# A change to a kernel

A Trainium2 kernel in raw Bass. Each change is traced through the code before it is run; then its result is given, and at the end why.

## The inputs

From the reference program:

~~~python
kernel_name = 'mk_seq_postln_d1_jaxref_r8_218c4b'
~~~

The reference program's inputs, by name, type and shape:

~~~text
L0_attn_x: float32 [16, 256, 128]
L0_attn_ln0_w: float32 [128]
L0_attn_ln0_b: float32 [128]
L0_attn_ln1_w: float32 [128]
L0_attn_ln1_b: float32 [128]
L0_attn_ln2_w: float32 [128]
L0_attn_ln2_b: float32 [128]
L0_attn_time_decay: float32 [128]
L0_attn_time_first: float32 [128]
L0_attn_tmk: float32 [128]
L0_attn_tmv: float32 [128]
L0_attn_tmr: float32 [128]
L0_attn_Wk: float32 [128, 128]
L0_attn_Wv: float32 [128, 128]
L0_attn_Wr: float32 [128, 128]
L0_attn_Wo: float32 [128, 128]
L0_attn_cmk: float32 [128]
L0_attn_cmr: float32 [128]
L0_attn_Wfk: float32 [512, 128]
L0_attn_Wfr: float32 [128, 128]
L0_attn_Wfv: float32 [128, 512]
L0_ffn_Ws1: float32 [128, 512]
L0_ffn_bs1: float32 [512]
L0_ffn_Ws2: float32 [256, 128]
L0_ffn_bs2: float32 [128]
L0_ffn_We1: float32 [12, 128, 768]
L0_ffn_be1: float32 [12, 768]
L0_ffn_We2: float32 [12, 384, 128]
L0_ffn_be2: float32 [12, 128]
L0_ffn_Wr: float32 [128, 12]
L0_ffn_br: float32 [12]
~~~

## The kernel

This version passes the check below. Parts that the changes do not touch are left out, as marked.

~~~python
import concourse.bass as bass
from concourse import mybir
from contextlib import ExitStack
def build(nc, x, out, vecs, rows, sqw, wfk, wfv, wrt, ws1, ws2, we1, we2, be1, be2, bs2):
    F32, BF16 = mybir.dt.float32, mybir.dt.bfloat16
    I32, U32 = mybir.dt.int32, mybir.dt.uint32
    ALU = mybir.AluOpType
    ACT = mybir.ActivationFunctionType
    AX = mybir.AxisListType
    ds = bass.ds
    B, T, C = x.shape
    P = 128
    N = B * T
    NT = N // P
    CT = 4
    CH = NT // CT
    W = CT * P
    SQ = W // T
    E = we1.shape[0]
    HR = we2.shape[1]
    HK = HR // P
    H1 = 2 * HR
    HF = wfk.shape[1] // P
# ... lines 24 to 30 left out
    EPS, NEG, TAU = 1e-5, -1e38, 1.5
# ... lines 32 to 41 left out
    with ctx:
        def sb(name, shape, dt=F32):
            return ctx.enter_context(nc.sbuf_tensor(name, shape, dt))
# ... lines 45 to 54 left out
        sq_sb = sb("sq_sb", [P, 5, C])
# ... lines 56 to 58 left out
        wfv_sb = sb("wfv_sb", [P, HF, C])
# ... lines 60 to 64 left out
        LN1W, LN1B, LN2W, LN2B, DECAY, FIRST, TMK, TMV, TMR, CMK, CMR, BS1 = range(12)
        NB = (E * C + C) // P
        braw = sb("braw", [P, NB])
        bleft = sb("bleft", [P, NB])
        bleft2 = sb("bleft2", [P, NB])
        bpart = [sb(f"bpart{n}", [P, NB], BF16) for n in range(3)]
        B2 = E * C // P
        be1_sb = sb("be1_sb", [E, H1])
        ones_row = sb("ones_row", [1, E])
        of_expert = sb("of_expert", [E, TILES])
        tile_bias = sb("tile_bias", [P, H1 // P, TILES])
# ... lines 76 to 82 stand in the diff
        ones_bf = sb("ones_bf", [P, P], BF16)
        upper = sb("upper", [P, P], BF16)
        lane_i = sb("lane_i", [P, P], I32)
        lane_bf = sb("lane_bf", [P, P], BF16)
        lane_f = sb("lane_f", [P, P])
        part_i = sb("part_i", [P, 1], I32)
        part_f = sb("part_f", [P, 1])
        left_i = sb("left_i", [P, NJ], I32)
# ... lines 91 to 96 left out
        half = sb("half", [P, CT])
        eps4 = sb("eps4", [P, CT])
        minus4 = sb("minus4", [P, CT])
        wait_here = sb("wait_here", [1, 1])
        lg = sb("lg", [P, NT, E])
        block_buffers = ExitStack()
        def tmp(name, shape, dt=F32):
            return block_buffers.enter_context(nc.sbuf_tensor(name, shape, dt))
# ... lines 105 to 111 stand in the diff
        z0w = tmp("z0w", [P, CT, C])
# ... lines 113 to 129 stand in the diff
        x1c = tmp("x1c", [P, CT, C])
        z2 = tmp("z2", [P, CT, C])
        h2T = tmp("h2T", [P, SQ, T + 1])
        d2 = tmp("d2", [P, SQ, T])
        xk2 = tmp("xk2", [P, W])
        kf = tmp("kf", [P, HF, W])
        th2 = tmp("th2", [P, W])
        x2c = tmp("x2c", [P, W])
        s13 = tmp("s13", [P, CT, C])
        x3c = tmp("x3c", [P, CT, C])
        xnc = tmp("xnc", [P, CT, C])
        xnTc = tmp("xnTc", [P, W])
# ... lines 142 to 180 left out
        gsh = sb("gsh", [P, HS, W])
        ash = sb("ash", [P, HS, W])
# ... lines 183 to 193 left out
        before = scratch("before", [1, TILES, E])
# ... lines 195 to 204 left out
        fst = [sb(f"fst{m}", [P, CT, 6]) for m in range(2)]
        fmv = [sb(f"fmv{m}", [P, CT, 2]) for m in range(2)]
        fve = [sb(f"fve{m}", [P, CT]) for m in range(2)]
        fne = [sb(f"fne{m}", [P, CT]) for m in range(2)]
        frs = [sb(f"frs{m}", [P, CT]) for m in range(2)]
        fnm = [sb(f"fnm{m}", [P, CT]) for m in range(2)]
        banks = [ctx.enter_context(nc.psum_tensor(f"bank{i}", [P, 512], F32)) for i in range(8)]
        pk, pv, pr, pT, pf0, pf1, pkv, po = banks
# ... lines 213 to 221 stand in the diff
            s[n] = sem(n)
        first_block = ExitStack()
        block = first_block.enter_context(nc.Block())
        @block.sync
        def _(sp):
            sp.dma_start(x_all[:, 0:CT, :], x_v[:, 0:CT, :]).then_inc(s["x_loaded"], 16)
            sp.dma_start(rows_sb[:, :], rows.partition_broadcast(P)).then_inc(s["w_loaded"], 16)
            sp.dma_start(v_sb[:, :], vecs).then_inc(s["w_loaded"], 16)
            sp.dma_start(sq_sb[:, :, :], sqw.rearrange("s p c -> p s c")).then_inc(s["w_loaded"], 16)
            sp.dma_start(wfk_sb[:, :], wfk).then_inc(s["w_loaded"], 16)
            sp.dma_start(wfv_sb[:, :, :], wfv.rearrange("(j p) c -> p j c", p=P)).then_inc(s["w_loaded"], 16)
            sp.dma_start(wrt_sb[:, :], wrt).then_inc(s["w_loaded"], 16)
            with sp.Fori(1, CH) as c:
# ... lines 235 to 243 left out
            with sp.Fori(0, CH) as c:
                sp.wait_ge(s["xn_ready"], c + 1)
                sp.dma_start(table_v[:, ds(c * CT, CT), :], xnc[:, :, :]).then_inc(s["table_written"], 16)
                sp.wait_ge(s["xnT_ready"], c + 1)
                sp.dma_start(xnT_all[:, ds(c * W, W)], xnTc[:, :]).then_inc(s["xnT_kept"], 16)
        DEPTH = 4
        def pipeline(eng, turn):
            def run(i):
                def at(lag, step, *args):
                    if not isinstance(i, int) or 0 <= i - lag < CH:
                        step(i - lag, *args)
                turn(i, at)
            for i in range(DEPTH):
                run(i)
            with eng.Fori(DEPTH, CH) as i:
# ... lines 259 to 264 stand in the diff
        @block.vector
        def _(v):
            nv = nc.vector
# ... lines 268 to 274 stand in the diff
            nv.memset(ones_row[:, :], 1.0)
            nv.memset(minus4[:, :], -1.0)
            nv.memset(half[:, :], -0.5).then_inc(s["edges"], 1)
            def prepare():
                v.wait_ge(s["w_loaded"], 6 * 16)
                nv.tensor_scalar(dec[:, 1:2], col(CMR), -1.0, 1.0, ALU.mult, ALU.add)
                nv.tensor_scalar(dec[:, 2:5], v_sb[:, TMK:TMR + 1], -1.0, 1.0, ALU.mult, ALU.add).then_inc(s["scaled"], 1)
                v.wait_ge(s["scaled"], 1)
                for n in range(3):
                    nv.tensor_scalar(mixa[:, n, :], sq_sb[:, n, :], col(TMK + n), None, ALU.mult)
# ... lines 285 to 292 stand in the diff
                v.wait_ge(s["iotas"], 1)
                nv.tensor_copy(lane_bf[:, :], lane_i[:, :])
                nv.tensor_copy(lane_f[:, :], lane_i[:, :])
                nv.tensor_copy(part_f[:, :], part_i[:, :])
                nv.tensor_copy(left_bf[:, :], left_i[:, :])
                nv.tensor_copy(thr_f[:, :], thr_i[:, :])
                nv.tensor_copy(keep_first[:, :], keep_i[:, :]).then_inc(s["scaled"], 1)
            def split_biases():
                v.wait_ge(s["expert_w_loaded"], 7 * 16)
                for n, (of, to) in enumerate(((braw, bleft), (bleft, bleft2))):
                    nv.tensor_copy(bpart[n][:, :], of[:, :]).then_inc(s["split"], 1)
                    v.wait_ge(s["split"], 2 * n + 1)
                    nv.tensor_tensor(to[:, :], of[:, :], bpart[n][:, :], ALU.subtract).then_inc(s["split"], 1)
                    v.wait_ge(s["split"], 2 * n + 2)
                nv.tensor_copy(bpart[2][:, :], bleft2[:, :]).then_inc(s["split"], 1)
            def stats(n, tiles, c):
                bn = s["bn" + n]
                for t in range(CT):
                    last = nv.bn_stats(bst[n][:, t, :], tiles[:, t, :])
                last.then_inc(bn, 1)
                v.wait_ge(bn, c * 2 + 1)
                nv.memset(wait_here[:, :], 0.0)
                for t in range(CT):
                    last = nv.bn_aggr(mv[n][:, t, :], bst[n][:, t, :])
                last.then_inc(bn, 1)
            def stats0(c):
                after(v, "nmr0", c)
                v.wait_ge(s["x_loaded"], (c + 1) * 16)
                stats("0", x_all[:, ds(c * CT, CT), :], c)
            def stats1(c):
                after(v, "nmr1", c)
                v.wait_ge(s["x0_ready"], c + 1)
                stats("1", x0_all[:, ds(c * CT, CT), :], c)
            def stats2(c):
                after(v, "nmr2", c)
                v.wait_ge(s["x1_ready"], c + 1)
                stats("2", x1c, c)
            def stats3(c):
# ... lines 331 to 336 stand in the diff
                after(v, "delta_ready", c)
                v.wait_ge(s["k_ready"], c + 1)
                for q in range(SQ):
                    last = nv.tensor_tensor_scan(pp[:, q, 1:T + 1], dec[:, 0:1].to_broadcast([P, T]),
# ... lines 341 to 424 stand in the diff
        def _(a):
            na = nc.scalar
            a.wait_ge(s["w_loaded"], 6 * 16)
            na.activation(dec[:, 5:6], col(DECAY), ACT.Exp).then_inc(s["consts"], 1)
            def apply(n, to, of):
                for t in range(CT):
                    last = na.activation(to[:, t, :], of[:, t, :], ACT.Identity,
                                         bias=nmr[n][:, t:t + 1], scale=rstd[n][:, t:t + 1])
                return last
            def norm0(c):
                a.wait_ge(s["nmr0"], c + 1)
                after(a, "z0w_ready", c)
                apply("0", z0, x_all[:, ds(c * CT, CT), :]).then_inc(s["z0_ready"], 1)
            def norm1(c):
                a.wait_ge(s["nmr1"], c + 1)
                after(a, "hT_psum", c)
                apply("1", z1, x0_all[:, ds(c * CT, CT), :]).then_inc(s["z1_ready"], 1)
            def norm2(c):
                a.wait_ge(s["nmr2"], c + 1)
                after(a, "h2_psum", c)
                apply("2", z2, x1c).then_inc(s["z2_ready"], 1)
            def norm3(c):
                a.wait_ge(s["nmr3"], c + 1)
                after(a, "xnT_psum", c)
                after(a, "table_written", c * 16)
                apply("3", xnc, x3c).then_inc(s["xn_ready"], 1)
            def affine1(c):
                a.wait_ge(s["hT_psum"], c + 1)
                after(a, "r_ready", c)
                na.activation(hT[:, :, 1:T + 1], pT[:, :].rearrange("p (q t) -> p q t", t=T), ACT.Identity,
                              bias=col(LN1B), scale=col(LN1W)).then_inc(s["hT_ready"], 1)
            def affine2(c):
                a.wait_ge(s["h2_psum"], c + 1)
                after(a, "mixed2", c)
                after(a, "r2_ready", c)
                na.activation(h2T[:, :, 1:T + 1], pT[:, :].rearrange("p (q t) -> p q t", t=T), ACT.Identity,
                              bias=col(LN2B), scale=col(LN2W)).then_inc(s["h2_ready"], 1)
            def by_channel(c):
                a.wait_ge(s["xnT_psum"], c + 1)
# ... lines 464 to 479 stand in the diff
                a.wait_ge(s["po_ready"], c + 1)
                na.activation(x1c[:, :, :], po[:, :].rearrange("p (n c) -> p n c", c=C), ACT.Copy).then_inc(s["x1_ready"], 1)
            def gate(c):
                a.wait_ge(s["r_ready"], c + 1)
                after(a, "y_half", c)
                na.activation(th[:, :], pr[:, :], ACT.Tanh, scale=0.5).then_inc(s["th_ready"], 1)
            def gate2(c):
                a.wait_ge(s["r2_ready"], c + 1)
                after(a, "x2_step", c)
                na.activation(th2[:, :], pr[:, :], ACT.Tanh, scale=0.5).then_inc(s["th2_ready"], 1)
            def relu(c, j):
                a.wait_ge(s["fk_ready"], c * HF + j + 1)
                if j < 2:
                    after(a, "kv_ready", c)
                na.activation(kf[:, j, :], pf[j % 2][:, :], ACT.Relu).then_inc(s["relu_done"], 1)
            def square(c, j):
# ... lines 496 to 516 stand in the diff
            pipeline(a, turn)
        def over_deviation(g, ve, nm, rs, nmr_, mv_, step, c, ready):
            ng = nc.gpsimd
            ng.tensor_tensor(ve[:, :], mv_[:, :, 1], eps4[:, :], ALU.add)
            ng.tensor_tensor(nm[:, :], mv_[:, :, 0], minus4[:, :], ALU.mult).then_inc(step, 1)
            g.wait_ge(step, c * 2 + 1)
            ng.tensor_tensor(rs[:, :], ve[:, :], half[:, :], ALU.pow).then_inc(step, 1)
            g.wait_ge(step, c * 2 + 2)
            ng.tensor_tensor(nmr_[:, :], nm[:, :], rs[:, :], ALU.mult).then_inc(ready, 1)
        @block.gpsimd
        def _(g):
            ng = nc.gpsimd
            ng.memset(ident[:, :], 0.0).then_inc(s["pool_consts"], 1)
            g.wait_ge(s["pool_consts"], 1)
            ng.affine_select(out=ident[:, :], in_=ident[:, :], compare_op=ALU.not_equal, fill=1.0,
                             base=0, pattern=[[-1, P]], channel_multiplier=1).then_inc(s["pool_consts"], 1)
            g.wait_ge(s["edges"], 1)
            ng.affine_select(out=upper[:, :], in_=ones_bf[:, :], compare_op=ALU.is_gt, fill=0.0,
                             base=0, pattern=[[1, P]], channel_multiplier=-1)
            ng.iota(lane_i[:, :], pattern=[[1, P]], base=0, channel_multiplier=0)
            ng.iota(part_i[:, :], pattern=[[1, 1]], base=0, channel_multiplier=1)
            ng.iota(left_i[:, :], pattern=[[-1, NJ]], base=NJ, channel_multiplier=0)
# ... lines 539 to 547 stand in the diff
                g.wait_ge(s["z0_ready"], c + 1)
                after(g, "x0_ready", c)
                ng.tensor_tensor(z0w[:, :, :], z0[:, :, :], ln0w.unsqueeze(1).to_broadcast([P, CT, C]),
                                 ALU.mult).then_inc(s["z0w_ready"], 1)
            def shift0(c):
                g.wait_ge(s["z0w_ready"], c + 1)
                ng.tensor_tensor(x0_all[:, ds(c * CT, CT), :], z0w[:, :, :],
                                 ln0b.unsqueeze(1).to_broadcast([P, CT, C]), ALU.add).then_inc(s["x0_ready"], 1)
            def change(c):
                g.wait_ge(s["h2_ready"], c + 1)
                after(g, "mixed2", c)
# ... lines 559 to 566 stand in the diff
            def residual(c):
                g.wait_ge(s["x1_ready"], c + 1)
# ... lines 569 to 583 stand in the diff
        @block.tensor
        def _(t):
            nt = nc.tensor
            t.wait_ge(s["w_loaded"], 6 * 16)
            t.wait_ge(s["mix_w_ready"], 1)
            t.wait_ge(s["pool_consts"], 2)
            t.wait_ge(s["edges"], 1)
            def turned(of):
                for n in range(CT):
                    last = nt.transpose(pT[:, n * P:(n + 1) * P], of[:, n, :], ident[:, :])
                return last
            def bank_free(i, *uses):
                for name, chunks in uses[:1] if not isinstance(i, int) else uses:
                    after(t, name, min(chunks, CH) if isinstance(i, int) else chunks)
            def mixed(c, n, to, name):
                o = to[:, :].rearrange("p (q t) -> p q t", t=T)
                nt.matmul(o, mixa[:, n, :], hT[:, :, 1:T + 1], start=True, stop=False)
                nt.matmul(o, mixb[:, n, :], hT[:, :, 0:T], start=False, stop=True).then_inc(s[name], 1)
            def keys(c):
                t.wait_ge(s["hT_ready"], c + 1)
                after(t, "delta_ready", c)
                mixed(c, 0, pk, "k_ready")
            def values(c):
                t.wait_ge(s["hT_ready"], c + 1)
                after(t, "ev_ready", c)
                mixed(c, 1, pv, "v_ready")
# ... lines 610 to 613 left out
            def turn1(c, i):
                t.wait_ge(s["z1_ready"], c + 1)
                bank_free(i, *turn1_bank(i))
                turned(z1).then_inc(s["hT_psum"], 1)
            def turn2(c, i):
                t.wait_ge(s["z2_ready"], c + 1)
                bank_free(i, *turn2_bank(i))
                turned(z2).then_inc(s["h2_psum"], 1)
            def turn3(c, i):
                t.wait_ge(s["xn_ready"], c + 1)
# ... lines 624 to 638 left out
            def receptance2(c, i):
                t.wait_ge(s["h2_ready"], c + 1)
                bank_free(i, *receptance2_bank(i))
                for n in range(CT):
                    q, at = n * P // T, n * P % T
# ... lines 644 to 646 left out
            def mixed_channels(c):
                t.wait_ge(s["sq_act"], (c + 1) * (HF // 2))
                t.wait_ge(s["sq_pool"], (c + 1) * (HF // 2))
                after(t, "x2_step", c)
                for n in range(CT):
                    for j in range(HF):
                        last = nt.matmul(pkv[:, n * P:(n + 1) * P], kf[:, j, n * P:(n + 1) * P], wfv_sb[:, j, :],
                                         start=j == 0, stop=j == HF - 1)
                last.then_inc(s["kv_ready"], 1)
            def rwkv(c):
                t.wait_ge(s["yT_ready"], c + 1)
                t.wait_ge(s["x0_ready"], c + 1)
                after(t, "x1_ready", c)
                for n in range(CT):
                    to = po[:, n * P:(n + 1) * P]
                    nt.matmul(to, ident[:, :], x0_all[:, ds(c * CT + n, 1), :].rearrange("p a c -> p (a c)"), start=True, stop=False)
                    last = nt.matmul(to, yT[:, n * P:(n + 1) * P], sq_sb[:, 3, :], start=False, stop=True)
                last.then_inc(s["po_ready"], 1)
            def receptance_bank(i):
                return ("th2_ready", i - 1), ("th_ready", i)
            def receptance2_bank(i):
                return ("th_ready", i), ("th2_ready", i - 2)
# ... lines 669 to 713 left out
        def _(sp):
            sp.wait_ge(s["table_written"], CH * 16)
            sp.wait_ge(s["xnT_kept"], CH * 16)
# ... lines 717 to 739 left out
            with sp.Fori(1, CH // YB) as r:
# ... lines 741 to 743 left out
            with sp.Fori(0, CH // 2) as r:
# ... lines 745 to 747 left out
            for b in range(2):
                sp.wait_ge(stored[b], CH // 2 * 16)
# ... lines 750 to 754 left out
        def after2(eng, name, count):
            if not (isinstance(count, int) and count <= 0):
                eng.wait_ge(name if not isinstance(name, str) else s2[name], count)
        def last_stage(eng, step):
            def steps(r):
                for m in range(YB):
                    step(r * YB + m, m, m % 2, r * (YB // 2) + m // 2, r)
            steps(0)
            if CH // YB > 2:
                with eng.Fori(1, CH // YB - 1) as r:
                    steps(r)
            steps(CH // YB - 1)
        def chunk_ahead(c, m, r):
            return None if isinstance(c, int) and c == CH - 1 else (c + 1, (m + 1) % YB, r + (m + 1) // YB)
        def later(c):
            return not (isinstance(c, int) and c == 0)
        @experts.gpsimd
        def _(g):
            ng = nc.gpsimd
            ng.memset(bias_rows[:, BS2:BS2 + C], 0.0).then_inc(s2["rows_zero"], 1)
            ng.memset(bias_rows[:, 0:BS2], 0.0).then_inc(s2["rows_zero"], 1)
            def gather(n):
# ... lines 777 to 780 left out
                ng.indirect_dma_start(xg[n % UX][:, :], None, table,
                                      bass.IndirectOffsetOnAxis(ap=row_in[:, n:n + 1], axis=0)).then_inc(gathered[n % UX], 16)
            def scatter(n):
                g.wait_ge(s2["yo_ready"], n + 1)
                ng.indirect_dma_start(routed, bass.IndirectOffsetOnAxis(ap=row_out[:, n:n + 1], axis=0), yo[n % U][:, :],
                                      None).then_inc(scattered[n % U], 16)
            def shared_act(c):
                for j in range(HS):
                    g.wait_ge(s2["sh_gelu"], c * HS + j + 1)
                    g.wait_ge(s2["sh_raw"], c * HS + j + 1)
                    ng.tensor_tensor(ash[:, j, :], ash[:, j, :], gsh[:, j, :], ALU.mult).then_inc(s2["sh_act"], 1)
            def shared_add(c):
                g.wait_ge(s2["sh_taken"], c + 1)
                ng.tensor_tensor(x_all[:, ds(c * CT, CT), :], x_all[:, ds(c * CT, CT), :],
                                 xn_all[:, ds(c * CT, CT), :], ALU.add).then_inc(s2["sh_added"], 1)
            shared_act(0)
            g.wait_ge(s2["xn_loaded"], 16)
            with g.Fori(1, CH - 2) as c:
                shared_act(c)
                shared_add(c - 1)
            for c in range(CH - 2, CH):
                shared_act(c)
                shared_add(c - 1)
            shared_add(CH - 1)
# ... lines 805 to 810 left out
            def deviation(c, b):
                g.wait_ge(s2["fin_ready"], c * 2 + 2)
                after2(g, "fin_out", c - 1)
                over_deviation(g, fve[b], fne[b], frs[b], fnm[b], fmv[b], s2["fin_pow"], c, s2["fin_nmr"])
            def add_first(c):
                at = ds(c * CT, CT)
                g.wait_ge(s2["first_weighed"], c + 1)
                ng.tensor_tensor(x_all[:, at, :], x_all[:, at, :], y_first[:, at, :], ALU.add).then_inc(s2["first_added"], 1)
            def step(c, m, b, uses, r):
                if later(c):
                    deviation(c - 1, 1 - b)
                if chunk_ahead(c, m, r):
                    add_first(c + 1)
            add_first(0)
            last_stage(g, step)
            deviation(CH - 1, 1)
        @experts.vector
        def _(v):
# ... lines 829 to 834 left out
            def over(ap, n):
                return ap.unsqueeze(2).to_broadcast([P, ap.shape[1], n])
            def under(ap, n):
                return ap.unsqueeze(1).to_broadcast([P, n, ap.shape[1]])
            for k, of in enumerate((lg, lg2)):
                routed_by(nv.tensor_reduce(top[k][:, :], of[:, :, :], AX.X, ALU.max))
                routed_by(nv.tensor_tensor(eq[:, :, :], of[:, :, :], over(top[k][:, :], E), ALU.is_equal))
                routed_by(nv.tensor_tensor(eq[:, :, :], eq[:, :, :], under(keep_first[:, :], NT), ALU.mult))
                routed_by(nv.tensor_reduce(which[:, :], eq[:, :, :], AX.X, ALU.max))
                routed_by(nv.tensor_tensor(pick[k][:, :, :], under(keep_first[:, :], NT), over(which[:, :], E), ALU.is_equal))
                if k == 0:
                    routed_by(nv.scalar_tensor_tensor(lg2[:, :, :], pick[0][:, :, :], -1e30, lg[:, :, :], ALU.mult, ALU.add))
            nv.tensor_tensor(fall[:, :], top[1][:, :], top[0][:, :], ALU.subtract).then_inc(s2["gap_ready"], 1)
            routed_by(nv.tensor_tensor(sel[:, :, :], pick[0][:, :, :], pick[1][:, :, :], ALU.add))
            v.wait_ge(s2["totals_ready"], 1)
            routed_by(nv.tensor_copy(tot[:, :, :], ps_tot[:, 0:NT * E].rearrange("p (n e) -> p e n", e=E)))
            routed_by(nv.tensor_tensor_scan(incl[:, :, :].rearrange("p e n -> p (e n)"),
                                            scan_on[:, :, :].rearrange("p e n -> p (e n)"),
                                            tot[:, :, :].rearrange("p e n -> p (e n)"), 0.0, ALU.mult, ALU.add))
            routed_by(nv.tensor_tensor(more[:, :, :], over(incl[:, :, NT - 1], NT), under(thr_f[:, :], E), ALU.is_gt))
            routed_by(nv.tensor_reduce(ntl[:, :], more[:, :, :], AX.X, ALU.add))
            routed_by(nv.tensor_tensor_scan(cumt[:, :], scan_on[:, 0, 1:E + 1], ntl[:, :], 0.0, ALU.mult, ALU.add))
            routed_by(nv.tensor_tensor(start[:, :], cumt[:, :], ntl[:, :], ALU.subtract))
            routed_by(nv.tensor_scalar(start[:, :], start[:, :], float(P), None, ALU.mult))
            routed_by(nv.tensor_tensor(more[:, :, :], incl[:, :, :], tot[:, :, :], ALU.subtract))
            routed_by(nv.tensor_tensor(more[:, :, :], more[:, :, :], over(start[:, :], NT), ALU.add))
            v.wait_ge(s2["prefix_ready"], 1)
            routed_by(nv.tensor_tensor(sc_pos[:, :, :], ps_pre[:, 0:NT * E].rearrange("p (n e) -> p n e", e=E),
                                       more[:, :, :].rearrange("p e n -> p n e"), ALU.add))
            for k in range(K):
                routed_by(nv.tensor_tensor(eq[:, :, :], pick[k][:, :, :], sc_pos[:, :, :], ALU.mult))
                routed_by(nv.tensor_reduce(slot[:, k, :], eq[:, :, :], AX.X, ALU.add))
# ... lines 867 to 871 left out
            routed_by(nv.tensor_tensor(before[:, :, :], cumt[0:1, :].unsqueeze(1).to_broadcast([1, TILES, E]),
                                       lane_f[0:1, 0:TILES].unsqueeze(2).to_broadcast([1, TILES, E]), ALU.is_le))
            routed_by(nv.tensor_reduce(owner_f[:, :], before[:, :, :], AX.X, ALU.add))
# ... lines 875 to 881 left out
            for lo, hi, at in ((0, U, 0), (U, SPAN, U)):
                routed_by(nv.tensor_tensor(owner_at[:, :, lo:hi], owner[:, at:at + TILES].rearrange("o (g m) -> o g m", m=U)[:, :, 0:hi - lo],
                                           places[:, lo:hi].unsqueeze(1).to_broadcast([1, GROUPS, hi - lo]), ALU.mult))
            for n, (lo, hi) in enumerate(((0, LOW), (LOW, SPAN))):
                routed_by(nv.tensor_reduce(part_of[n][:, :], owner_at[:, :, lo:hi], AX.X, ALU.add))
# ... lines 887 to 890 left out
            routed_by(nv.tensor_scalar(pad_f[:, :], lane_f[:, 0:TILES], float(P), part_f[:, 0:1], ALU.mult, ALU.add))
            nv.tensor_scalar(of_expert[:, :], ps_tot[0:E, 0:TILES], part_f[0:E, 0:1], None,
                             ALU.is_equal).then_inc(s2["of_expert_ready"], 1)
            def map_batch(q, b):
                after2(v, "map_used", q - 1)
                nv.tensor_tensor(oh_lane[b][:, :, :], lane_j[:, ds(q * JB, JB)].unsqueeze(2).to_broadcast([P, JB, P]),
                                 lane_bf[:, :].unsqueeze(1).to_broadcast([P, JB, P]), ALU.is_equal)
                nv.tensor_tensor(oh_tile[b][:, :, :], tile_j[:, ds(q * JB, JB)].unsqueeze(2).to_broadcast([P, JB, TILES]),
                                 lane_bf[:, 0:TILES].unsqueeze(1).to_broadcast([P, JB, TILES]),
                                 ALU.is_equal).then_inc(s2["tiles_step"], 1)
                v.wait_ge(s2["tiles_step"], q + 1)
                nv.tensor_scalar(tile_val[b][:, :, 0, :], oh_tile[b][:, :, :], part_f[:, 0:1], None, ALU.mult)
                nv.tensor_tensor(tile_val[b][:, :, 1, :], oh_tile[b][:, :, :],
                                 left_bf[:, ds(q * JB, JB)].unsqueeze(2).to_broadcast([P, JB, TILES]),
                                 ALU.mult).then_inc(s2["tiles_ready"], 1)
# ... lines 906 to 912 left out
            nv.tensor_scalar(row_f[:, :], ps_map[:, TILES:2 * TILES], -float(P), float(SLOTS), ALU.mult, ALU.add)
            nv.scalar_tensor_tensor(row_pad[:, :], ps_map[:, TILES:2 * TILES], 0.0, pad_f[:, :], ALU.is_equal,
                                    ALU.mult).then_inc(s2["rows_step"], 1)
            v.wait_ge(s2["rows_step"], 1)
            nv.tensor_tensor(row_g[:, :], row_f[:, :], row_pad[:, :], ALU.add).then_inc(s2["rows_step"], 1)
            v.wait_ge(s2["rows_step"], 2)
            nv.tensor_tensor(row_out[:, :], row_g[:, :], ps_map[:, 0:TILES], ALU.add).then_inc(s2["rows_step"], 1)
            v.wait_ge(s2["rows_step"], 3)
            nv.tensor_scalar(row_in[:, :], row_out[:, :], N - 1, None, ALU.bitwise_and).then_inc(s2["rows_ready"], 1)
            def act_of(n):
                for j in range(HK):
                    at = slice(j * P, (j + 1) * P)
# ... lines 925 to 927 left out
                    nv.scalar_tensor_tensor(actT[n % UA][:, at], ps_a[j][:, 0:P], tile_bias[:, j, n:n + 1], gl[n % 2][:, at],
                                            ALU.add, ALU.mult).then_inc(s2["act_ready"], 1)
# ... lines 930 to 940 left out
            routed_by(nv.tensor_scalar(total[:, :], rel[:, :], 1.0, None, ALU.add))
            routed_by(nv.reciprocal(wt[0][:, :], total[:, :]))
            nv.tensor_tensor(wt[1][:, :], rel[:, :], wt[0][:, :], ALU.mult).then_inc(s2["weights_ready"], 1)
            v.wait_ge(s2["weights_ready"], 1)
            def step(c, m, b, uses, r):
                v.wait_ge(y_loaded[m], (r + 1) * 32)
                v.wait_ge(s2["first_added"], c + 1)
                after2(v, "fin_out", c - 1)
                for t in range(CT):
                    last = nv.scalar_tensor_tensor(fin[b][:, t, :], y_second[:, ds(c * CT + t, 1), :].rearrange("p a c -> p (a c)"),
                                                   wt[1][:, ds(c * CT + t, 1)],
                                                   x_all[:, ds(c * CT + t, 1), :].rearrange("p a c -> p (a c)"), ALU.mult, ALU.add)
                last.then_inc(s2["fin_sum"], 1)
                v.wait_ge(s2["fin_sum"], c + 1)
                for t in range(CT):
                    last = nv.bn_stats(fst[b][:, t, :], fin[b][:, t, :])
                last.then_inc(s2["fin_ready"], 1)
                v.wait_ge(s2["fin_ready"], c * 2 + 1)
                nv.memset(wait_here[:, :], 0.0)
                for t in range(CT):
                    last = nv.bn_aggr(fmv[b][:, t, :], fst[b][:, t, :])
                last.then_inc(s2["fin_ready"], 1)
            last_stage(v, step)
        @experts.scalar
        def _(a):
            na = nc.scalar
            def shared(c):
                for j in range(HS):
                    a.wait_ge(s2["sh_gate"], c * HS + j + 1)
                    after2(a, "sh_act", (c - 1) * HS + j + 1)
                    na.activation(gsh[:, j, :], sh_ps[HS + j][:, :], ACT.Gelu, bias=col(BS1 + HS + j)).then_inc(s2["sh_gelu"], 1)
                for j in range(HS):
# ... lines 973 to 975 left out
                    na.activation(ash[:, j, :], sh_ps[j][:, :], ACT.Identity, bias=col(BS1 + j)).then_inc(s2["sh_raw"], 1)
            def shared_take(c):
                a.wait_ge(s2["sh_out"], c + 1)
                na.activation(x_all[:, ds(c * CT, CT), :], sh_y[:, :].rearrange("p (n c) -> p n c", c=C),
                              ACT.Copy).then_inc(s2["sh_taken"], 1)
            shared(0)
            with a.Fori(1, CH) as c:
                shared(c)
                shared_take(c - 1)
            shared_take(CH - 1)
            a.wait_ge(s2["bias_psum"], 1)
            na.activation(tile_bias[:, :, :].rearrange("p j n -> p (j n)"), ps_pre[:, 0:H1 // P * TILES],
                          ACT.Copy).then_inc(s2["bias_ready"], 1)
            a.wait_ge(s2["bias_ready"], 1)
            def take_x(n):
                a.wait_ge(s2["xT_psum"], n + 1)
                after2(a, "up_ready", (n - U + 1) * HK)
                na.activation(xT[n % U][:, :], ps_x[:, 0:P], ACT.Copy).then_inc(s2["xT_ready"], 1)
            def gelu_of(n):
                for j in range(HK):
                    a.wait_ge(s2["gate_ready"], n * HK + j + 1)
                    after2(a, "act_ready", (n - 2) * HK + j + 1)
                    na.activation(gl[n % 2][:, j * P:(j + 1) * P], ps_g[j][:, 0:P], ACT.Gelu,
                                  bias=tile_bias[:, HK + j, n:n + 1]).then_inc(s2["gelu_ready"], 1)
# ... lines 1000 to 1006 left out
            na.activation(rel[:, :], fall[:, :], ACT.Exp, scale=1.0 / TAU).then_inc(s2["fall_exp"], 1)
            def normed(c, b, uses):
                a.wait_ge(s2["fin_nmr"], c + 1)
                after2(a, stored[b], uses * 16)
                for t in range(CT):
                    last = na.activation(fo[b][:, t, :], fin[b][:, t, :], ACT.Identity,
                                         bias=fnm[b][:, t:t + 1], scale=frs[b][:, t:t + 1])
                last.then_inc(s2["fin_out"], 1)
            def weigh(c, m, r):
                a.wait_ge(y_loaded[m], (r + 1) * 32)
                for t in range(CT):
                    row = y_first[:, ds(c * CT + t, 1), :].rearrange("p a c -> p (a c)")
                    last = na.activation(row, row, ACT.Copy, scale=wt[0][:, ds(c * CT + t, 1)])
                last.then_inc(s2["first_weighed"], 1)
            def step(c, m, b, uses, r):
                ahead = chunk_ahead(c, m, r)
                if ahead:
                    weigh(*ahead)
                if later(c):
                    normed(c - 1, 1 - b, uses - (1 - b))
            a.wait_ge(s2["weights_ready"], 1)
            weigh(0, 0, 0)
            last_stage(a, step)
            normed(CH - 1, 1, CH // 2 - 1)
        @experts.tensor
        def _(t):
            nt = nc.tensor
            t.wait_ge(s["expert_w_loaded"], 7 * 16)
            t.wait_ge(s["xnT_kept"], CH * 16)
# ... lines 1036 to 1043 left out
            def shared_in(c, parts=(GATE, UP)):
                for half_, name, free in parts:
                    for j in range(HS):
                        after2(t, free, c * HS - HS + j + 1)
                        nt.matmul(sh_ps[half_ + j][:, :], ws1_sb[:, (half_ + j) * P:(half_ + j + 1) * P],
                                  xnT_all[:, ds(c * W, W)], start=True, stop=True).then_inc(s2[name], 1)
# ... lines 1050 to 1058 left out
            def map_batch(q, b):
                t.wait_ge(s2["tiles_ready"], q + 1)
                for j in range(JB):
                    last = nt.matmul(ps_map[:, 0:2 * TILES], oh_lane[b][:, j, :],
                                     tile_val[b][:, j, :, :].rearrange("p a n -> p (a n)"),
                                     start=isinstance(q, int) and q == 0 and j == 0,
                                     stop=isinstance(q, int) and q == NQ - 1 and j == JB - 1)
# ... lines 1066 to 1101 left out
            LEAD = CH - 2
# ... lines 1103 to 1117 left out
            shared_in(CH - 1)
            shared_out(CH - 2)
            bias_of_tiles()
            pair(0)
            shared_out(CH - 1)
# ... lines 1123 to 1127 left out
            t.wait_ge(s2["sh_gelu"], CH * HS)
            t.wait_ge(s2["sh_raw"], CH * HS)
# ... lines 1130 to 1132 left out
            def group(r):
                for m in range(UX):
# ... lines 1135 to 1139 left out
                    if isinstance(n, int) and n == 0:
                        t.wait_ge(s2["sh_taken"], CH)
                    if not (isinstance(n, int) and n + 2 >= TILES):
                        turn_x((m + 2) % UX, n + 2, r + (m + 2) // UX)
                    if not (isinstance(n, int) and n == 0):
# ... lines 1145 to 1151 left out
def kernel(**inputs):
# ... lines 1153 to 1159 left out
    arrays = {
# ... lines 1161 to 1163 left out
        "sqw": np.stack([a[f"attn_{n}"].T for n in ("Wk", "Wv", "Wr", "Wo", "Wfr")]),
        "wfk": a["attn_Wfk"].T,
        "wfv": a["attn_Wfv"].T,
# ... lines 1167 to 1181 left out
~~~

## The check

Each version is built for the chip and then run in the instruction-level simulator with its race detector on. The run must end, and the outputs must be finite and agree with the reference within bounds. A version can fail by a data race, a semaphore race, a deadlock, NaN or inf, wrong values, a read of memory that it has not written, or a refusal by the build. The simulator fills memory that was never written with NaN and refuses most reads of bytes that still belong to an earlier tile.

## Change 1, to the kernel above

~~~diff
--- before.py
+++ after.py
@@ -76,7 +76,7 @@
         rows_sb = sb("rows_sb", [P, 2 * C + E])
         ln0w, ln0b, br_sb = rows_sb[:, 0:C], rows_sb[:, C:2 * C], rows_sb[:, 2 * C:2 * C + E]
         mix2 = sb("mix2", [P, 2, C])
-        dec = sb("dec", [P, 6])
+        dec = sb("dec", [P, 7])
         def col(n):
             return v_sb[:, n:n + 1]
         ident = sb("ident", [P, P])
@@ -105,7 +105,6 @@
         bst = {n: tmp(f"bst{n}", [P, CT, 6]) for n in "0123"}
         mv = {n: tmp(f"mv{n}", [P, CT, 2]) for n in "0123"}
         veps = {n: tmp(f"veps{n}", [P, CT]) for n in "0123"}
-        negm = {n: tmp(f"negm{n}", [P, CT]) for n in "0123"}
         rstd = {n: tmp(f"rstd{n}", [P, CT]) for n in "0123"}
         nmr = {n: tmp(f"nmr{n}", [P, CT]) for n in "0123"}
         z0 = tmp("z0", [P, CT, C])
@@ -113,17 +112,13 @@
         z1 = tmp("z1", [P, CT, C])
         hT = tmp("hT", [P, SQ, T + 1])
         pp = tmp("pp", [P, SQ, T + 1])
-        ab = tmp("ab", [P, 2, SQ, T + 1])
-        gap = tmp("gap", [P, 2, W])
-        below_p = tmp("below_p", [P, 2, W])
-        below_m = tmp("below_m", [P, 2, W])
-        e_plus = tmp("e_plus", [P, 2, W])
-        e_minus = tmp("e_minus", [P, 2, W])
-        old_in_state, new_in_output = e_plus[:, 0, :], e_plus[:, 1, :]
-        new_in_state, old_in_output = e_minus[:, 0, :], e_minus[:, 1, :]
-        e2v = tmp("e2v", [P, W])
-        new_v = tmp("new_v", [P, W])
-        nd = tmp("nd", [P, 2, W])
+        ba = tmp("ba", [P, 2, W + 1])
+        gap = tmp("gap", [P, W])
+        clipped = tmp("clipped", [P, 4, W])
+        ex = tmp("ex", [P, 6, W])
+        old_in_output, old_in_state, new_in_state, new_in_output = (ex[:, n, :] for n in range(4))
+        dn = tmp("dn", [P, 2, W])
+        gated = tmp("gated", [P, W])
         th = tmp("th", [P, W])
         rec = tmp("rec", [P, W])
         yT = tmp("yT", [P, W])
@@ -213,9 +208,9 @@
         pf = (pf0, pf1)
         s = {}
         for n in ("w_loaded mix_w_ready x_loaded consts pool_consts edges scaled "
-                  "bn0 bn1 bn2 bn3 pow0 pow1 pow2 pow3 nmr0 nmr1 nmr2 nmr3 "
+                  "bn0 bn1 bn2 bn3 var0 var1 var2 var3 pow0 pow1 pow2 pow3 nmr0 nmr1 nmr2 nmr3 "
                   "z0_ready z0w_ready x0_ready z1_ready hT_psum hT_ready k_ready v_ready r_ready "
-                  "pp_ready delta_ready gaps_ready exp_ready ev_ready states_ready rec_ready s13_ready y_half nd_ready den_ready th_ready yT_ready "
+                  "pp_ready delta_ready clipped exp_ready ev_ready states_ready rec_ready s13_ready y_half nd_ready den_ready th_ready yT_ready "
                   "po_ready x1_ready z2_ready h2_psum h2_ready d2_ready mixed2 fk_ready relu_done split "
                   "sq_pool sq_act r2_ready th2_ready kv_ready x2_step x3_ready xn_ready xnT_psum xnT_ready "
                   "logits_psum logits_ready table_written xnT_kept expert_w_loaded iotas").split():
@@ -259,6 +254,9 @@
                 run(i)
             for i in range(CH, CH + DEPTH):
                 run(i)
+        def first_norm(i, k, step, *args):
+            if isinstance(i, int) and 2 * i + k < CH:
+                step(2 * i + k, *args)
         def after(eng, name, count):
             if not (isinstance(count, int) and count <= 0):
                 eng.wait_ge(s[name], count)
@@ -268,7 +266,7 @@
             nv.memset(hT[:, :, 0:1], 0.0)
             nv.memset(h2T[:, :, 0:1], 0.0)
             nv.memset(pp[:, :, 0:1], NEG)
-            nv.memset(ab[:, :, :, 0:1], 0.0)
+            nv.memset(ba[:, :, 0:1], 0.0)
             nv.memset(ones_bf[:, :], 1.0)
             nv.memset(scan_on[:, :, :], 1.0)
             nv.memset(eps4[:, :], EPS)
@@ -285,8 +283,11 @@
                     last = nv.tensor_scalar(mixb[:, n, :], sq_sb[:, n, :], dec[:, 2 + n:3 + n], None, ALU.mult)
                 nv.tensor_scalar(mix2[:, 0, :], sq_sb[:, 4, :], col(CMR), None, ALU.mult)
                 last = nv.tensor_scalar(mix2[:, 1, :], sq_sb[:, 4, :], dec[:, 1:2], None, ALU.mult)
+                nv.tensor_scalar(sq_sb[:, 3, :], sq_sb[:, 3, :], 0.5, None, ALU.mult)
+                last = nv.tensor_scalar(wfv_sb[:, :, :], wfv_sb[:, :, :], 0.5, None, ALU.mult)
                 last.then_inc(s["mix_w_ready"], 1)
                 v.wait_ge(s["consts"], 1)
+                nv.tensor_scalar(dec[:, 6:7], col(FIRST), -1.0, None, ALU.mult)
                 nv.tensor_scalar(dec[:, 0:1], dec[:, 5:6], -1.0, None, ALU.mult).then_inc(s["scaled"], 1)
                 v.wait_ge(s["scaled"], 2)
                 nv.memset(scan_on[:, :, 0:1], 0.0)
@@ -331,6 +332,15 @@
                 after(v, "nmr3", c)
                 v.wait_ge(s["x3_ready"], c + 1)
                 stats("3", x3c, c)
+            def guarded(c, n):
+                after(v, "nmr" + n, c)
+                v.wait_ge(s["bn" + n], c * 2 + 2)
+                nv.tensor_scalar(veps[n][:, :], mv[n][:, :, 1], EPS, None, ALU.add).then_inc(s["var" + n], 1)
+            def shift_of(c, n):
+                v.wait_ge(s["pow" + n], c + 1)
+                after(v, ("z0_ready", "z1_ready", "z2_ready", "xn_ready")[int(n)], c)
+                nv.scalar_tensor_tensor(nmr[n][:, :], mv[n][:, :, 0], -1.0, rstd[n][:, :], ALU.mult,
+                                        ALU.mult).then_inc(s["nmr" + n], 1)
             def by_sequence(ap):
                 return ap.rearrange("p (q t) -> p q t", t=T)
             def maximum(c):
@@ -341,84 +351,88 @@
                                                  pk[:, q * T:(q + 1) * T], NEG, ALU.add, ALU.max)
                 last.then_inc(s["pp_ready"], 1)
             def gaps(c):
-                after(v, "gaps_ready", c)
+                after(v, "clipped", c)
                 v.wait_ge(s["pp_ready"], c + 1)
-                nv.scalar_tensor_tensor(by_sequence(gap[:, 0, :]), pp[:, :, 0:T], dec[:, 0:1], by_sequence(pk[:, :]),
-                                        ALU.add, ALU.subtract)
-                nv.scalar_tensor_tensor(by_sequence(gap[:, 1, :]), by_sequence(pk[:, :]), col(FIRST), pp[:, :, 0:T],
-                                        ALU.add, ALU.subtract).then_inc(s["delta_ready"], 1)
+                nv.tensor_tensor(by_sequence(gap[:, :]), by_sequence(pk[:, :]), pp[:, :, 0:T],
+                                 ALU.subtract).then_inc(s["delta_ready"], 1)
+            def clip(c):
+                after(v, "exp_ready", c)
+                v.wait_ge(s["delta_ready"], c + 1)
+                for n, (edge, op) in enumerate(((dec[:, 6:7], ALU.max), (dec[:, 0:1], ALU.max),
+                                                (dec[:, 0:1], ALU.min), (dec[:, 6:7], ALU.min))):
+                    last = nv.tensor_scalar(clipped[:, n, :], gap[:, :], edge, None, op)
+                last.then_inc(s["clipped"], 1)
             def weigh_v(c):
                 after(v, "states_ready", c)
                 after(v, "den_ready", c)
                 v.wait_ge(s["exp_ready"], c + 1)
                 v.wait_ge(s["v_ready"], c + 1)
-                nv.tensor_tensor(e2v[:, :], new_in_state, pv[:, :], ALU.mult)
-                nv.tensor_tensor(new_v[:, :], new_in_output, pv[:, :], ALU.mult).then_inc(s["ev_ready"], 1)
+                nv.tensor_tensor(ex[:, 4:6, :], ex[:, 2:4, :], pv[:, :].unsqueeze(1).to_broadcast([P, 2, W]),
+                                 ALU.mult).then_inc(s["ev_ready"], 1)
             def states(c):
                 after(v, "nd_ready", c)
                 v.wait_ge(s["ev_ready"], c + 1)
-                for q in range(SQ):
-                    at = slice(q * T, (q + 1) * T)
-                    nv.tensor_tensor_scan(ab[:, 0, q, 1:T + 1], old_in_state[:, at], e2v[:, at], 0.0, ALU.mult, ALU.add)
-                    last = nv.tensor_tensor_scan(ab[:, 1, q, 1:T + 1], old_in_state[:, at], new_in_state[:, at], 0.0,
-                                                 ALU.mult, ALU.add)
-                last.then_inc(s["states_ready"], 1)
+                nv.tensor_tensor_scan(ba[:, 0, 1:W + 1], old_in_state, new_in_state, 0.0, ALU.mult, ALU.add)
+                nv.tensor_tensor_scan(ba[:, 1, 1:W + 1], old_in_state, ex[:, 4, :], 0.0,
+                                      ALU.mult, ALU.add).then_inc(s["states_ready"], 1)
             def carried(c):
                 after(v, "yT_ready", c)
                 v.wait_ge(s["states_ready"], c + 1)
-                for n in range(2):
-                    last = nv.tensor_tensor(by_sequence(nd[:, n, :]), ab[:, n, :, 0:T], by_sequence(old_in_output), ALU.mult)
-                last.then_inc(s["nd_ready"], 1)
+                nv.tensor_tensor(dn[:, :, :], old_in_output.unsqueeze(1).to_broadcast([P, 2, W]), ba[:, :, 0:W],
+                                 ALU.mult).then_inc(s["nd_ready"], 1)
             def one_over(c):
                 after(v, "yT_ready", c)
                 v.wait_ge(s["den_ready"], c + 1)
-                nv.reciprocal(rec[:, :], nd[:, 1, :]).then_inc(s["rec_ready"], 1)
+                nv.reciprocal(rec[:, :], dn[:, 0, :]).then_inc(s["rec_ready"], 1)
             def output(c):
                 v.wait_ge(s["den_ready"], c + 1)
                 v.wait_ge(s["th_ready"], c + 1)
-                after(v, "po_ready", c)
-                nv.scalar_tensor_tensor(yT[:, :], th[:, :], 1.0, nd[:, 0, :], ALU.add, ALU.mult).then_inc(s["y_half"], 1)
-                v.wait_ge(s["y_half"], c + 1)
-                v.wait_ge(s["rec_ready"], c + 1)
-                nv.scalar_tensor_tensor(yT[:, :], yT[:, :], 0.5, rec[:, :], ALU.mult, ALU.mult).then_inc(s["yT_ready"], 1)
+                after(v, "yT_ready", c)
+                nv.scalar_tensor_tensor(gated[:, :], th[:, :], 1.0, dn[:, 1, :], ALU.add, ALU.mult).then_inc(s["y_half"], 1)
             def mix(c):
                 v.wait_ge(s["d2_ready"], c + 1)
                 after(v, "fk_ready", c * HF)
                 nv.scalar_tensor_tensor(by_sequence(xk2[:, :]), d2[:, :, :], col(CMK), h2T[:, :, 0:T],
                                         ALU.mult, ALU.add).then_inc(s["mixed2"], 1)
-            def x3(c):
+            def x2(c):
                 v.wait_ge(s["th2_ready"], c + 1)
                 v.wait_ge(s["kv_ready"], c + 1)
                 after(v, "x3_ready", c)
                 nv.scalar_tensor_tensor(x2c[:, :], th2[:, :], 1.0, pkv[:, :], ALU.add, ALU.mult).then_inc(s["x2_step"], 1)
-                v.wait_ge(s["x2_step"], c + 1)
-                v.wait_ge(s["s13_ready"], c + 1)
-                after(v, "xn_ready", c)
-                nv.scalar_tensor_tensor(x3c[:, :, :].rearrange("p n c -> p (n c)"), x2c[:, :], 0.5,
-                                        s13[:, :, :].rearrange("p n c -> p (n c)"),
-                                        ALU.mult, ALU.add).then_inc(s["x3_ready"], 1)
             def logits(c):
                 v.wait_ge(s["logits_psum"], c + 1)
                 nv.tensor_tensor(lg[:, ds(c * CT, CT), :], pT[:, 0:CT * E].rearrange("p (n e) -> p n e", e=E),
                                  br_sb.unsqueeze(1).to_broadcast([P, CT, E]), ALU.add).then_inc(s["logits_ready"], 1)
             def turn(i, at):
-                at(0, stats0)
+                at(1, shift_of, "1")
+                first_norm(i, 0, stats0)
+                at(4, x2)
+                at(3, stats2)
+                first_norm(i, 0, guarded, "0")
                 if isinstance(i, int) and i == 0:
                     prepare()
                 if isinstance(i, int) and i == 2:
                     split_biases()
-                at(3, stats2)
+                at(3, guarded, "2")
                 at(2, weigh_v)
-                at(4, x3)
+                first_norm(i, 0, shift_of, "0")
+                at(3, shift_of, "2")
+                first_norm(i, 1, stats0)
+                at(2, states)
                 at(4, stats3)
-                at(2, states)
+                first_norm(i, 1, guarded, "0")
                 at(2, carried)
+                at(4, guarded, "3")
                 at(1, maximum)
+                at(4, shift_of, "3")
                 at(3, mix)
                 at(1, gaps)
+                first_norm(i, 1, shift_of, "0")
                 at(2, one_over)
+                at(1, clip)
                 at(2, output)
                 at(0, stats1)
+                at(0, guarded, "1")
                 at(4, logits)
             pipeline(v, turn)
         @block.scalar
@@ -464,16 +478,13 @@
                 after(a, "logits_psum", c)
                 after(a, "xnT_kept", c * 16)
                 na.activation(xnTc[:, :], pT[:, :], ACT.Copy).then_inc(s["xnT_ready"], 1)
-            def below(c):
-                a.wait_ge(s["delta_ready"], c + 1)
-                after(a, "exp_ready", c)
-                na.activation(below_p[:, :, :], gap[:, :, :], ACT.Relu, scale=-1.0)
-                na.activation(below_m[:, :, :], gap[:, :, :], ACT.Relu).then_inc(s["gaps_ready"], 1)
             def factors(c):
-                a.wait_ge(s["gaps_ready"], c + 1)
+                a.wait_ge(s["clipped"], c + 1)
                 after(a, "den_ready", c)
-                na.activation(e_plus[:, :, :], below_p[:, :, :], ACT.Exp, scale=-1.0)
-                na.activation(e_minus[:, :, :], below_m[:, :, :], ACT.Exp, scale=-1.0).then_inc(s["exp_ready"], 1)
+                for n, (scale, shift) in enumerate(((-1.0, dec[:, 6:7]), (-1.0, dec[:, 0:1]), (1.0, dec[:, 5:6]),
+                                                    (1.0, col(FIRST)))):
+                    last = na.activation(ex[:, n, :], clipped[:, n, :], ACT.Exp, bias=shift, scale=scale)
+                last.then_inc(s["exp_ready"], 1)
             def x1(c):
                 after(a, "s13_ready", c)
                 after(a, "z2_ready", c)
@@ -496,21 +507,21 @@
                 a.wait_ge(s["relu_done"], c * HF + j + 1)
                 na.activation(kf[:, j, :], kf[:, j, :], ACT.Square).then_inc(s["sq_act"], 1)
             def turn(i, at):
+                at(2, factors)
+                first_norm(i, 0, norm0)
                 at(4, relu, 1)
-                at(2, below)
                 at(4, square, 1)
                 at(4, relu, 2)
                 at(4, relu, 3)
                 at(4, square, 3)
-                at(2, factors)
                 at(3, x1)
                 at(1, norm1)
                 at(1, affine1)
                 at(3, norm2)
+                first_norm(i, 1, norm0)
                 at(3, affine2)
                 at(2, gate)
                 at(4, norm3)
-                at(0, norm0)
                 at(3, gate2)
                 at(4, by_channel)
                 at(3, relu, 0)
@@ -539,9 +550,9 @@
             ng.iota(thr_i[:, :], pattern=[[P, NT]], base=0, channel_multiplier=0)
             ng.iota(keep_i[:, :], pattern=[[-1, E]], base=E, channel_multiplier=0).then_inc(s["iotas"], 1)
             def deviation(c, n):
-                g.wait_ge(s["bn" + n], c * 2 + 2)
+                g.wait_ge(s["var" + n], c + 1)
                 after(g, ("z0_ready", "z1_ready", "z2_ready", "xn_ready")[int(n)], c)
-                over_deviation(g, veps[n], negm[n], rstd[n], nmr[n], mv[n], s["pow" + n], c, s["nmr" + n])
+                ng.tensor_tensor(rstd[n][:, :], veps[n][:, :], half[:, :], ALU.pow).then_inc(s["pow" + n], 1)
             def weigh0(c):
                 if isinstance(c, int) and c == 0:
                     g.wait_ge(s["w_loaded"], 6 * 16)
@@ -559,8 +570,18 @@
                 ng.tensor_tensor(d2[:, :, :], h2T[:, :, 1:T + 1], h2T[:, :, 0:T], ALU.subtract).then_inc(s["d2_ready"], 1)
             def add_new(c):
                 g.wait_ge(s["nd_ready"], c + 1)
-                ng.tensor_tensor(nd[:, 0, :], nd[:, 0, :], new_v[:, :], ALU.add)
-                ng.tensor_tensor(nd[:, 1, :], nd[:, 1, :], new_in_output, ALU.add).then_inc(s["den_ready"], 1)
+                ng.tensor_tensor(dn[:, :, :], dn[:, :, :], ex[:, 3:6:2, :], ALU.add).then_inc(s["den_ready"], 1)
+            def quotient(c):
+                g.wait_ge(s["rec_ready"], c + 1)
+                g.wait_ge(s["y_half"], c + 1)
+                after(g, "po_ready", c)
+                ng.tensor_tensor(yT[:, :], gated[:, :], rec[:, :], ALU.mult).then_inc(s["yT_ready"], 1)
+            def x3(c):
+                g.wait_ge(s["x2_step"], c + 1)
+                g.wait_ge(s["s13_ready"], c + 1)
+                after(g, "xn_ready", c)
+                ng.tensor_tensor(x3c[:, :, :].rearrange("p n c -> p (n c)"), x2c[:, :],
+                                 s13[:, :, :].rearrange("p n c -> p (n c)"), ALU.add).then_inc(s["x3_ready"], 1)
             def square(c, j):
                 g.wait_ge(s["relu_done"], c * HF + j + 1)
                 ng.tensor_tensor(kf[:, j, :], kf[:, j, :], kf[:, j, :], ALU.mult).then_inc(s["sq_pool"], 1)
@@ -569,15 +590,20 @@
                 after(g, "x3_ready", c)
                 ng.tensor_tensor(s13[:, :, :], x1c[:, :, :], x_all[:, ds(c * CT, CT), :], ALU.add).then_inc(s["s13_ready"], 1)
             def turn(i, at):
-                at(0, deviation, "0")
-                at(4, deviation, "3")
+                first_norm(i, 0, deviation, "0")
+                at(4, x3)
                 at(3, change)
                 at(2, add_new)
-                at(0, weigh0)
-                at(0, shift0)
+                first_norm(i, 0, weigh0)
+                first_norm(i, 0, shift0)
+                first_norm(i, 1, deviation, "0")
+                at(4, deviation, "3")
                 at(3, residual)
                 at(3, square, 0)
                 at(3, square, 2)
+                at(2, quotient)
+                first_norm(i, 1, weigh0)
+                first_norm(i, 1, shift0)
                 at(0, deviation, "1")
                 at(2, deviation, "2")
             pipeline(g, turn)
~~~

### Trace

1. The diff, hunk by hunk.
- `dec` grows to 7 columns; `negm` goes.
- `ab`, `below_*`, `e_*`, `e2v`, `new_v`, `nd` give way to `ba` [P,2,W+1], `gap` [P,W], `clipped` [P,4,W], `ex` [P,6,W], `dn` [P,2,W], `gated`.
- Semaphores: `var0..3` are added and `clipped` replaces `gaps_ready`.
- `first_norm` maps turn i to chunks 2i and 2i+1.
- The edge memset moves from `ab` to `ba`.
- `prepare` halves `sq_sb[:, 3, :]` and `wfv_sb`, and writes `dec[:, 6:7]`.
- Vector gains `guarded`, `shift_of` and `clip`; the instructions within `states` and within `carried` are merged, and `output` and `x2` are cut short. Its turn is reordered.
- Scalar drops `below`, rewrites `factors` and reorders its turn, `norm0` moving near the top.
- Pool's `deviation` becomes one pow; `quotient` and `x3` are added; its turn is reordered.

2. Do the four exponents match the old ones? Let w = `dec[:, 0:1]` = -exp(decay), u = FIRST, g = k - pp. The old code gave exp(-relu(g+u)) for the old term in the output. The new code gives exp(-max(g,-u) - u), with `dec[:, 6:7]` = -u. The others are exp(-max(g,w)+w), exp(min(g,w)-w) with bias `dec[:, 5:6]` = -w, and exp(min(g,-u)+u). All four equal the old forms.

3. Does one scan over W leak state between sequences? At each sequence start pp is `NEG` = -1e38, so g is near 1e38 and both old factors are exp(-1e38) = 0. The scan multiplies the carried state by 0, and `carried` multiplies the earlier sequence's last state by 0. The values are finite, and column 0 of `ba` is memset. This holds.

4. Do the halves agree? y is (th+1)·num·rec without the 0.5, and Wo carries it. `x2` drops 0.5, and `wfv_sb` carries it. The final `last` is the `wfv_sb` write, whose `mix_w_ready` the tensor engine awaits before any matmul. Both halves are accounted for.

5. Norm buffers. `guarded` writes `veps` after `bn` 2c+2; pool waits `var` c+1; `shift_of` waits `pow` c+1. `rstd` is rewritten only after `z*_ready` c, which follows `nmr` c and so the vector's own read of `rstd`. `mv` is rewritten by `stats`, behind `after(v, "nmr" + n, c)`. Closed by those waits.

6. Buffers of the mixing stage. `gated` is rewritten after `yT_ready` c, following pool's read; `yT` after `po_ready` c. `ex` 4:6 is rewritten after `states_ready` and `den_ready`, so pool's read of `ex[:, 3:6:2, :]` (3 and 5) has ended. Pool operands are all SBUF, as the Trainium skill's PSUM page requires of GpSimd. `weigh_v` has one PSUM tensor input, within the same page's limit.

7. What is CH? The input shape [16, 256, 128] with `P = 128` and `CT = 4` gives N = 4096, NT = 32 and CH = 8. `with eng.Fori(DEPTH, CH)` needs CH above 4 for a steady loop, and `N - 1` as a bit mask makes N, hence CH, a power of two. Both fit 8. With 8, `first_norm` covers chunks 0 to 7 in static turns 0 to 3, exactly all.

8. Turn 0 by hand. Vector: stats0(0), guarded(0), prepare, shift_of(0,"0") waiting `pow0` 1; pool's first step gives it. stats0(1), guarded(1), shift_of(1,"0") waits `pow0` 2; pool reaches it after weigh0(0) and shift0(0), fed by scalar norm0(0). stats1(0) needs `x0_ready` 1. All progress.

9. Turn 1. Vector: shift_of(0,"1"), chunk 2's norm, stats0(3), maximum(0). Scalar: norm0(2), norm1(0), affine1(0), norm0(3). maximum(0) needs affine1(0), which stands after norm0(2), whose `nmr0` 3 vector has already produced. Progress.

10. Turn 2. Vector: shift_of(1,"1"), stats0(4), guarded(4), weigh_v(0) on scalar's factors(0), shift_of(4,"0"), stats0(5), states, carried, maximum(1), gaps(1), shift_of(5,"0"), one_over, output(0). output needs `th_ready` 1; scalar's gate(0) follows norm0(5), which needs `nmr0` 6, already issued by vector. Pool's quotient(0) stands before weigh0(5) and gets rec and y_half. Pool's closing deviation(0,"2") waits for `var2`, from vector's turn 3; nothing it blocks is needed before that unless turn 3 itself asks.

11. Turn 3, chunk 6 = 2·3+0. Vector order: `at(1, shift_of, "1")`, stats0(6), x2 skipped (3-4 < 0), then `at(3, stats2)` with c = 0, and only afterwards `first_norm(i, 0, guarded, "0")` and `first_norm(i, 0, shift_of, "0")`. stats2(0) does `v.wait_ge(s["x1_ready"], c + 1)`, so `x1_ready` ≥ 1.
Who increments it? Only scalar's `x1`, called as `at(3, x1)`, so x1(0) is in scalar's turn 3.

12. What stands before x1(0) on scalar in turn 3? `at(2, factors)` is factors(1), with `clipped` 2 from vector's turn 2: passes. Then `first_norm(i, 0, norm0)` is norm0(6), whose first line is `a.wait_ge(s["nmr0"], c + 1)`: `nmr0` ≥ 7. The relu and square entries are lag 4 and skipped. x1(0) stands behind norm0(6).
`nmr0` reaches 7 only through vector's shift_of(6,"0"), since pool no longer increments it. Through turn 2 its count is 6.

13. Could another path break this? Vector stops at stats2(0) holding `nmr0` at 6; scalar stops at norm0(6) holding `x1_ready` at 0. Each queue issues in order, so neither passes its wait. Pool's deviation(0,"2") also waits on `var2` behind stats2(0), and pool's deviation(6,"0") waits behind that. In the earlier turns stats2 is absent, so the cycle first closes here. The old scalar turn put `at(0, norm0)` after x1, and pool made `nmr0`. The cycle needs chunk 6 to exist, CH ≥ 7; step 7 supports that.

14. Weighing. Arithmetic and buffer ordering close in steps 2 to 6. The circular wait in steps 11 and 12 is on every schedule with CH = 8 or more, and the run is expected to stop in turn 3 before any output appears.

Verdict before the run: it deadlocks (chance of passing: 9 in 100).

### Result

The version deadlocked.

~~~text
DeadlockException: Deadlock detected!
simulate(): machine quiescent with 15 timeline(s) still parked — deadlock:
  Core 0: ACT waits for DVE, DVE waits for ACT.
  The program has branches, so an instruction said to be still to come may never run.
  Core 0: ACT is stuck at I-902 (EventSemaphore, just before kernel.py:445): nmr0 (Sem119) is 6 and must be >= 7. DVE I-389 (TensorScalarPtr, kernel.py:342) would add 1, but comes 16 instru
~~~

## Trying a fix

Steps 11 to 13 found this: ACT's wait for `nmr0` 7 is norm0(6), with 6 counted; DVE's missing add is `shift_of`(6,"0"), behind stats2(0), which awaits x1(0). A second cycle lies behind it: norm0(7) precedes affine2(0), which Pool's change(0) needs before deviation(7,"0"). Both norms must follow `affine2`.

~~~diff
--- before.py
+++ after.py
@@ -509,5 +509,4 @@
             def turn(i, at):
                 at(2, factors)
-                first_norm(i, 0, norm0)
                 at(4, relu, 1)
                 at(4, square, 1)
@@ -519,8 +518,9 @@
                 at(1, affine1)
                 at(3, norm2)
-                first_norm(i, 1, norm0)
                 at(3, affine2)
                 at(2, gate)
                 at(4, norm3)
+                first_norm(i, 0, norm0)
+                first_norm(i, 1, norm0)
                 at(3, gate2)
                 at(4, by_channel)
~~~

In turn 3 x1(0) and affine2(0) now precede both norms, so stats2(0), change(0) and mix(0) can finish and `nmr0` reaches 7 and 8. norm0(7) still needs weigh0(6), which norm0(6) feeds. Turns 0 to 2 also progress. The norms stand where `norm0` stood before the change. The risk left is the unprinted tensor order, likely keys(2) before receptance(2), and Pool's `quotient` behind `square`; passing is likelier than not. Chance of passing: 77 in 100.

The patched version passed the check.

The run confirms that both rings are gone in the simulator; the patched version was not run on a chip. The patch cures the fault. "Both norms must follow `affine2`" is too strong: by the printed lines, norm0(6) has to follow x1(0), not affine2(0), and norm0(7) has to follow affine2(0). Neither move was run alone. The change's early start of `norm0` on ACT is given up. The forecast's tensor order was a guess at left-out lines.

## Why change 1 failed

The deciding rule comes from the code, together with the Trainium skill's TensorE page, which calls ACT and DVE strict FIFO: a wait holds back all later work of its engine, so no producer may stand behind a wait that its own result has to release. The masked ring through Pool breaks the same rule.

Before the change, `at(0, norm0)` stood after x1 and affine2 on ACT, and Pool made `nmr0` with deviation "0" first in its turn. DVE's part, `stats0`, stood first in its own turn, ahead of `stats2` and `mix`.

A chip would hang as well (not run): the Trainium skill's hang page lists an unsatisfiable set of semaphore waits among the usual causes.

The trace in hindsight. Steps 11 and 12 decided it, and they hold. Step 7 took CH = 8 from the input shape; the result agrees that chunk 6 exists. Step 10 leaves out `split_biases()` in turn 2, but its conclusion stands. The trace did not follow norm0(7), so the second ring, through affine2(0), went unnamed until the try. The arithmetic of steps 2 to 4 was never tested by the failing run's result, but the patched version keeps those lines and passed.

To carry over. When a wait or its producer is moved within an engine's turn or to another engine, walk each turn in which a lagged stage begins, and check that nothing placed after the wait feeds, directly or through other engines, a wait standing before its producer.
